# A change to a kernel

A Trainium2 kernel in Tile for eight cores. Each change is traced through the code before it is run; then its result is given, and at the end why.

## The inputs

From the reference program:

~~~python
kernel_name = 'mk_recurrent_d1_jaxref_r4_57ef6a'
~~~

The reference program's inputs, by name, type and shape, before any split over the cores:

~~~text
L0_attn_x: bfloat16 [4, 1024, 256]
L0_attn_Wq: bfloat16 [256, 1024]
L0_attn_bq: bfloat16 [1024]
L0_attn_Wkv: bfloat16 [256, 256]
L0_attn_bkv: bfloat16 [256]
L0_attn_Wo: bfloat16 [1024, 256]
L0_ffn_router_w: bfloat16 [256, 8]
L0_ffn_router_b: bfloat16 [8]
L0_ffn_w1: bfloat16 [8, 256, 1024]
L0_ffn_b1: bfloat16 [8, 1024]
L0_ffn_w2: bfloat16 [8, 1024, 256]
L0_ffn_b2: bfloat16 [8, 256]
~~~

## The kernel

This version passes the check below.

~~~python
import math
import ml_dtypes
import numpy as np
import concourse.bass as bass
import concourse.tile as tile
from concourse import libnrt, mybir
dt = mybir.dt
AF = mybir.ActivationFunctionType
ALU = mybir.AluOpType
AX = mybir.AxisListType
BF, F16, F32, I32, U32 = dt.bfloat16, dt.float16, dt.float32, dt.int32, dt.uint32
T, D, H, HD, E, FF = 1024, 256, 8, 128, 8, 1024
NB = T // 128
CAP = 512
SCALE = 1.0 / math.sqrt(HD)
NEG = -1.0e30
def input_shard_spec():
    return {"L0_attn_x": (("core_a", "core_b"), None, None)}
def _tables():
    pos = np.arange(T, dtype=np.float32)[:, None]
    inv = np.exp(-math.log(10000.0) * np.arange(0, HD, 2, dtype=np.float32) / HD).astype(np.float32)
    ang = pos * inv[None, :]
    pe = np.zeros((T, HD), np.float32)
    pe[:, 0::2] = np.sin(ang)
    pe[:, 1::2] = np.cos(ang)
    blk = pe.reshape(NB, 64, 2, HD).transpose(0, 2, 1, 3)
    pe_k = np.ascontiguousarray(blk.reshape(T, HD).T).astype(np.float16)
    pe_q = np.stack([np.ascontiguousarray(blk[:, h].reshape(512, HD).T) for h in range(2)]).astype(np.float16)
    r = np.arange(64)
    ktok = (2 * r[None, :] + np.arange(2)[:, None]).reshape(128)
    mask = np.zeros((2, 128, 192), np.float32)
    for h in range(2):
        m = np.where(ktok[None, :] > (2 * r + h)[:, None], NEG, 0.0)
        mask[h, :, 0:128] = np.concatenate([m, m])
        mask[h, :, 128:192] = np.where(m.T < 0, 0.0, 1.0)
    return pe_k, pe_q, mask.astype(ml_dtypes.bfloat16)
def kernel(tc, ins, outs):
    nc = tc.nc
    out = outs[0]
    x = ins["L0_attn_x"]
    pid = nc.partition_id()
    half = pid % 2
    pe_k_np, pe_q_np, mask_np = _tables()
    pe_k_d = nc.inline_tensor(pe_k_np, name="pe_k_table")
    pe_q_d = nc.inline_tensor(pe_q_np, name="pe_q_table")
    mask_d = nc.inline_tensor(mask_np, name="mask_table")
    with (
        tc.sbuf_pool(name="const", bufs=1) as cp,
        tc.sbuf_pool(name="work", bufs=2) as wp,
        tc.tile_pool(name="dr", bufs=1, space=bass.MemoryType.DRAM) as dp,
        tc.psum_pool(name="ps_v", bufs=3) as ps_v,
        tc.psum_pool(name="ps_t", bufs=1) as ps_t,
    ):
        V = nc.vector
        ps_s_cm = tc.psum_pool(name="ps_s", bufs=2)
        ps_s = ps_s_cm.__enter__()
        xk = cp.tile([128, NB, D], BF, name="xk", tag="ba")
        xv = x[0].rearrange("(g j r s) d -> g s r j d", g=2, r=64, s=2)
        for g in (1, 0):
            for s in range(2):
                eng = nc.sync if s == 0 else nc.scalar
                eng.dma_start(out=xk[64 * s:64 * s + 64, 4 * g:4 * g + 4, :], in_=xv[g, s])
        vec = cp.tile([128, 128], BF, name="vec")
        V.memset(vec[:], 0.0)
        wact = cp.tile([128, 1], F32, name="wact")
        V.memset(wact[:], 0.0)
        nc.scalar.activation(wact[:], wact[:], AF.Exp)
        wkv = cp.tile([128, 2, 256], BF, name="wkv")
        nc.sync.dma_start(out=wkv[:], in_=ins["L0_attn_Wkv"][:, :].rearrange("(k p) n -> p k n", p=128))
        wq = cp.tile([128, 2, 1024], BF, name="wq", tag="bb")
        nc.sync.dma_start(out=wq[:], in_=ins["L0_attn_Wq"][:, :].rearrange("(k p) n -> p k n", p=128))
        nc.scalar.dma_start(out=vec[0:8, :], in_=ins["L0_attn_bq"][:].rearrange("(a b) -> a b", b=128))
        nc.scalar.dma_start(out=vec[8:10, :], in_=ins["L0_attn_bkv"][:].rearrange("(a b) -> a b", b=128))
        nc.scalar.dma_start(out=vec[10:74, :], in_=ins["L0_ffn_b1"][:, :].rearrange("e (a b) -> (e a) b", b=128))
        nc.scalar.dma_start(out=vec[74:90, :], in_=ins["L0_ffn_b2"][:, :].rearrange("e (a b) -> (e a) b", b=128))
        peq = cp.tile([128, 512], F16, name="peq")
        nc.sync.dma_start(out=peq[:], in_=pe_q_d[bass.ds(half, 1)].rearrange("s p n -> (s p) n"))
        pek = cp.tile([128, T], F16, name="pek")
        nc.sync.dma_start(out=pek[:], in_=pe_k_d[:, :])
        maskb = cp.tile([128, 192], BF, name="maskb")
        nc.sync.dma_start(out=maskb[:], in_=mask_d[bass.ds(half, 1)].rearrange("s p n -> (s p) n"))
        bvb = cp.tile([128, HD], BF, name="bvb")
        nc.sync.dma_start(out=bvb[:], in_=ins["L0_attn_bkv"][HD:2 * HD].partition_broadcast(128))
        wo = cp.tile([128, H, D], BF, name="wo")
        w1 = cp.tile([128, E, 2, FF], BF, name="w1")
        w2 = cp.tile([128, E, 8, D], BF, name="w2")
        xo = cp.tile([128, 4, D], BF, name="xo")
        nc.sync.dma_start(out=xo[:], in_=x[0].rearrange("(t p s) d -> s p t d", p=128, s=2)[bass.ds(half, 1)].rearrange("s p t d -> (s p) t d"))
        rw = cp.tile([128, 2, E], BF, name="rw")
        nc.sync.dma_start(out=rw[:], in_=ins["L0_ffn_router_w"][:, :].rearrange("(k p) e -> p k e", p=128))
        rb = cp.tile([128, E], BF, name="rb")
        nc.sync.dma_start(out=rb[:], in_=ins["L0_ffn_router_b"][:].partition_broadcast(128))
        for e in range(E):
            nc.sync.dma_start(out=w1[:, e], in_=ins["L0_ffn_w1"][e].rearrange("(k p) n -> p k n", p=128))
            nc.sync.dma_start(out=w2[:, e], in_=ins["L0_ffn_w2"][e].rearrange("(c p) n -> p c n", p=128))
        nc.sync.dma_start(out=wo[:], in_=ins["L0_attn_Wo"][:, :].rearrange("(h p) n -> p h n", p=128))
        warm = cp.tile([128, 512], BF, name="warm")
        V.memset(warm[:], 0.0)
        wps0 = ps_t.tile([128, 512], F32, name="wps0", tag="pt")
        for i in range(21):
            nc.tensor.matmul(wps0[:], lhsT=warm[:, 0:128], rhs=warm[:], start=True, stop=True)
        mhalf = cp.tile([128, 12], F32, name="mhalf")
        nc.gpsimd.memset(mhalf[:], -0.5)
        id16 = cp.tile([128, 128], F16, name="id16")
        nc.gpsimd.memset(id16[:], 1.0)
        nc.gpsimd.affine_select(out=id16[:], in_=id16[:], pattern=[[-1, 128]], compare_op=ALU.is_equal, fill=0.0, base=0, channel_multiplier=1)
        idb = cp.tile([128, 128], BF, name="idb")
        V.tensor_copy(out=idb[:], in_=id16[:])
        ones = cp.tile([128, 128], BF, name="ones")
        nc.gpsimd.memset(ones[:], 1.0)
        mv = cp.tile([128, 12, 2], F32, name="mv")
        rstd = cp.tile([128, 12], F32, name="rstd")
        nmr = cp.tile([128, 12], F32, name="nmr")
        xn = cp.tile([128, NB, D], F16, name="xn", tag="bc")
        xno = cp.tile([128, 4, D], BF, name="xno")
        xnT = cp.tile([128, 2, T], F16, name="xnT", tag="bd")
        kT = cp.tile([128, T], F16, name="kT")
        v = cp.tile([128, NB, HD + 1], BF, name="v")
        nc.gpsimd.memset(v[:, :, HD:HD + 1], 1.0)
        vt = cp.tile([128, 128], F32, name="vt")
        q16 = cp.tile([128, NB, H, 64], F16, name="q16")
        h64 = half * 64
        ANCHOR = {}
        def behind(ins, key):
            if key in ANCHOR:
                tc.add_manual_dep(ins.ins, ANCHOR[key].ins.name, mybir.DependencyInfo(mybir.DependencyClass.NoSync, mybir.DependencyReason.DATA), reason="keeps the queue free for the first scores")
        def ln_stats(src, base):
            sts = []
            for j in range(4):
                st = wp.tile([128, 6], F32, name="st", bufs=4)
                behind(V.bn_stats(out=st[:], in_=src[:, j, :]), "dve")
                sts.append(st)
                if j:
                    V.bn_aggr(out=mv[:, base + j - 1, :], in_=sts[j - 1][:])
            V.bn_aggr(out=mv[:, base + 3, :], in_=sts[3][:])
            ve = wp.tile([128, 4], F32, name="ve")
            V.tensor_scalar(out=ve[:], in0=mv[:, base:base + 4, 1], scalar1=1e-5, scalar2=None, op0=ALU.add)
            nc.gpsimd.tensor_tensor(out=rstd[:, base:base + 4], in0=ve[:], in1=mhalf[:, base:base + 4], op=ALU.pow)
        def ln_apply(src, dst, base, eng=V, js=range(4)):
            for j in js:
                eng.tensor_scalar(out=dst[:, j, :], in0=src[:, j, :], scalar1=mv[:, base + j, 0:1], scalar2=rstd[:, base + j:base + j + 1], op0=ALU.subtract, op1=ALU.mult)
        def ln_mixed(g):
            b = 4 * g
            V.scalar_tensor_tensor(out=nmr[:, b:b + 4], in0=mv[:, b:b + 4, 0], scalar=-1.0, in1=rstd[:, b:b + 4], op0=ALU.mult, op1=ALU.mult)
            for j in (b + 2, b + 3):
                nc.scalar.activation(xn[:, j, :], xk[:, j, :], AF.Identity, scale=rstd[:, j:j + 1], bias=nmr[:, j:j + 1])
            ln_apply(xk[:, b:b + 4, :], xn[:, b:b + 4, :], b, V, (0, 1))
        def xn_transpose(g):
            tp = ps_v.tile([128, 2, 512], F16, name="tp", tag="pv")
            for j in (0, 1, 2, 3):
                for k in range(2):
                    nc.tensor.transpose(tp[:, k, 128 * j:128 * j + 128], xn[:, 4 * g + j, 128 * k:128 * k + 128], id16[:])
            for k in range(2):
                eng = V.tensor_copy if k == 0 else nc.scalar.copy
                eng(xnT[:, k, 512 * g:512 * g + 512], tp[:, k, :])
        def kproj(g):
            kp = ps_v.tile([128, 512], F32, name="kp", tag="pv")
            for k in range(2):
                nc.tensor.matmul(kp[:], lhsT=wkv[:, k, 0:128], rhs=xnT[:, k, 512 * g:512 * g + 512], start=(k == 0), stop=(k == 1))
            V.scalar_tensor_tensor(out=kT[:, 512 * g:512 * g + 512], in0=kp[:], scalar=vt[:, 8:9], in1=pek[:, 512 * g:512 * g + 512], op0=ALU.add, op1=ALU.add)
        def qproj(g, h2, pool, tag, acts):
            qp = pool.tile([128, 2, 512 if tag == "sp" else 256], F32, name="qp", tag=tag)
            for a in range(2):
                hd = 2 * h2 + a
                act = hd in acts
                qv = qp[:, a, 0:256].rearrange("p (m c) -> p m c", c=64)
                for k in range(2):
                    mm = nc.tensor.matmul(qv, lhsT=wq[:, k, 128 * hd:128 * hd + 128], rhs=xnT[:, k, 512 * g:512 * g + 512].rearrange("p (m c) -> p m c", c=128)[:, :, bass.ds(h64, 64)], start=(k == 0), stop=(k == 1 and not act))
                if act:
                    mm = nc.tensor.matmul(qp[:, a, 0:256], lhsT=id16[:], rhs=peq[:, 256 * g:256 * g + 256], start=False, stop=True)
            last = {"pe": mm}
            for a in range(2):
                hd = 2 * h2 + a
                qv = qp[:, a, 0:256].rearrange("p (m c) -> p m c", c=64)
                if hd in acts:
                    last["act"] = nc.scalar.activation(q16[:, 4 * g:4 * g + 4, hd, :], qv, AF.Identity, bias=vt[:, hd:hd + 1])
                else:
                    last["dve"] = V.scalar_tensor_tensor(out=q16[:, 4 * g:4 * g + 4, hd, :], in0=qv, scalar=vt[:, hd:hd + 1], in1=peq[:, 256 * g:256 * g + 256].rearrange("p (m c) -> p m c", c=64), op0=ALU.add, op1=ALU.add)
            return last
        def vproj(g):
            vp = ps_v.tile([128, 4, 128], F32, name="vp", tag="pv")
            for j in range(4):
                for k in range(2):
                    nc.tensor.matmul(vp[:, j, :], lhsT=xnT[:, k, 512 * g + 128 * j:512 * g + 128 * j + 128], rhs=wkv[:, k, 128:256], start=(k == 0), stop=(k == 1))
            V.tensor_tensor(out=v[:, 4 * g:4 * g + 4, 0:HD], in0=vp[:], in1=bvb[:].unsqueeze(1).to_broadcast([128, 4, HD]), op=ALU.add)
        with tc.manual_schedule():
            ln_stats(xk[:, 4:8, :], 4)
            ln_stats(xk[:, 0:4, :], 0)
            ln_mixed(1)
            xn_transpose(1)
            ln_mixed(0)
            vps = ps_t.tile([128, 128], BF, name="vps", tag="pt")
            nc.tensor.transpose(vps[:], vec[:], idb[:])
            V.tensor_copy(out=vt[:], in_=vps[:])
            kproj(1)
            qproj(1, 0, ps_s, "sp", (0, 1))
            qproj(1, 1, ps_s, "sp", (3,))
            xn_transpose(0)
            qproj(1, 2, ps_v, "pv", (5,))
            kproj(0)
            ANCHOR.update(qproj(1, 3, ps_t, "pt", (6,)))
        maskT = cp.tile([128, H, 64], BF, name="maskT")
        nc.gpsimd.tensor_copy(out=maskT[:], in_=maskb[:, 128:192].unsqueeze(1).to_broadcast([128, H, 64]))
        aT = cp.tile([128, H, NB, 64], BF, name="aT")
        s_sb = cp.tile([128, 4, D], BF, name="s_sb")
        rcall = cp.tile([128, 7, 4], F32, name="rcall")
        negc = cp.tile([128, 1], F32, name="negc")
        steps = []
        for m in range(NB - 1, 0, -1):
            js = [m] + list(range(m))
            for i in range(0, m + 1, 2):
                steps.append((m, js[i:i + 2]))
        sidx = {m: [i for i, st_ in enumerate(steps) if st_[0] == m] for m in range(1, NB)}
        pts, pvs = {}, {}
        def scores(i):
            m, js = steps[i]
            sp = ps_s.tile([128, 2, 512], F32, name="sp")
            qv = q16[:, m, :, :].rearrange("p a c -> p (a c)")
            for a, j in enumerate(js):
                nc.tensor.matmul(sp[:, a, :], lhsT=kT[:, 128 * j:128 * j + 128], rhs=qv, start=True, stop=True)
            if i == 0:
                cm = cp.tile([128, 1], BF, name="cm")
                V.tensor_reduce(out=cm[:], in_=sp[:, 1, :], op=ALU.max, axis=AX.X)
                cps = ps_t.tile([128, 1], F32, name="cps", tag="pt")
                nc.tensor.matmul(cps[:], lhsT=ones[:], rhs=cm[:], start=True, stop=True)
                V.tensor_scalar(out=negc[:], in0=cps[:], scalar1=-1.06 * SCALE / 128.0, scalar2=None, op0=ALU.mult)
            p0 = 2 * (i - sidx[m][0])
            if p0 == 0:
                pts[m] = wp.tile([128, NB, 512], BF, name="pt", tag="hh")
            n = len(js)
            nc.scalar.activation(pts[m][:, p0:p0 + n, :], sp[:, 0:n, :], AF.Exp, bias=negc[:, 0:1], scale=SCALE)
            if p0 == 0:
                V.tensor_tensor(out=pts[m][:, 0, :], in0=pts[m][:, 0, :], in1=maskT[:].rearrange("p a c -> p (a c)"), op=ALU.mult)
        def values(m, u):
            p = u // 2
            if u % 2 == 0:
                pvs[m, p] = ps_v.tile([128, 2, HD + 1], F32, name=f"pv{p}", tag="pv")
            pv = pvs[m, p]
            for j in list(range(m)) + [m]:
                pos = 0 if j == m else j + 1
                nc.tensor.matmul(pv[:, u % 2, :], lhsT=pts[m][:, pos, 128 * u:128 * u + 128], rhs=v[:, j, :], start=(j == 0), stop=(j == m))
            if u % 2 == 1:
                rc = rcall[:, m - 1, 2 * p:2 * p + 2]
                V.reciprocal(out=rc, in_=pv[:, :, HD])
                an = wp.tile([128, 2, HD], BF, name=f"an{p}", bufs=2)
                V.tensor_tensor(out=an[:], in0=pv[:, :, 0:HD], in1=rc.unsqueeze(2).to_broadcast([128, 2, HD]), op=ALU.mult)
                ans.setdefault(m, []).append(an)
        ans = {}
        def flush(m):
            tp = ps_t.tile([128, 4, 128], BF, name="atp", tag="pt")
            for u in range(4):
                nc.tensor.transpose(tp[:, u, :], ans[m][u // 2][:, u % 2, :], idb[:])
            V.tensor_copy(out=aT[:, :, m, :], in_=tp[:].rearrange("p u (h c) -> p (u h) c", h=2))
        def exact_v0(pT):
            ap_ = ps_v.tile([128, H, 64], F32, name="ap_", tag="pv")
            nc.tensor.matmul(ap_[:].rearrange("p h c -> p (h c)"), lhsT=v[:, 0, 0:HD], rhs=pT[:, 0, :], start=True, stop=True)
            V.tensor_copy(out=aT[:, :, 0, :], in_=ap_[:])
        FB = {}
        def first_block(stage):
            if stage == 0:
                sp = ps_v.tile([128, 4, 128], F32, name="sp0", tag="pv")
                for u in range(4):
                    nc.tensor.matmul(sp[:, u, :], lhsT=q16[:, 0, 2 * u:2 * u + 2, :].rearrange("p a c -> p (a c)"), rhs=kT[:, 0:128], start=True, stop=False)
                    nc.tensor.matmul(sp[:, u, :], lhsT=idb[:], rhs=maskb[:, 0:128], start=False, stop=True)
                nm = cp.tile([128, 4], F32, name="nm0")
                V.tensor_reduce(out=nm[:], in_=sp[:], op=ALU.max, axis=AX.X, negate=True)
                V.tensor_scalar(out=nm[:], in0=nm[:], scalar1=SCALE, scalar2=None, op0=ALU.mult)
                pr = FB["pr"] = cp.tile([128, 4, 128], F16, name="pr0")
                sm = FB["sm"] = cp.tile([128, 4], F32, name="sm0")
                for u in range(4):
                    nc.scalar.activation(pr[:, u, :], sp[:, u, :], AF.Exp, bias=nm[:, u:u + 1], scale=SCALE, accum_out=sm[:, u:u + 1])
            elif stage == 1:
                pr, sm = FB["pr"], FB["sm"]
                rc = cp.tile([128, 4], F32, name="rc0")
                V.reciprocal(out=rc[:], in_=sm[:])
                V.tensor_tensor(out=pr[:], in0=pr[:], in1=rc[:].unsqueeze(2).to_broadcast([128, 4, 128]), op=ALU.mult)
            elif stage == 2:
                tp = ps_v.tile([128, 4, 128], F16, name="ptp0", tag="pv")
                for u in range(4):
                    nc.tensor.transpose(tp[:, u, :], FB["pr"][:, u, :], id16[:])
                V.tensor_copy(out=pT0[:, 0, :], in_=tp[:].rearrange("p u c -> p (u c)"))
            else:
                exact_v0(pT0)
        def attn_exact_all():
            pT = cp.tile([128, NB, 512], F16, name="pT", tag="cs")
            slide = cp.tile([128, 15, 128], BF, name="slide", tag="bd")
            nc.gpsimd.memset(slide[:, 0:7, :], 0.0)
            nc.gpsimd.tensor_copy(out=slide[:, 7, :], in_=maskb[:, 0:128])
            nc.gpsimd.memset(slide[:, 8:15, :], NEG)
            sv = slide[:].rearrange("p b c -> p (b c)")
            with tc.For_i(1, NB) as m:
                for hp in range(4):
                    sps = []
                    mx2 = wp.tile([128, 2], F32, name="mx2")
                    for a in range(2):
                        sp = P["h"].tile([128, 512], F32, name="spx", tag="hp")
                        lhsT = q16[:, bass.ds(m, 1), 2 * hp:2 * hp + 2, :].rearrange("p m a c -> p (m a c)")
                        nc.tensor.matmul(sp[:], lhsT=lhsT, rhs=kT[:, 512 * a:512 * a + 512], start=True, stop=False)
                        nc.tensor.matmul(sp[:], lhsT=idb[:], rhs=sv[:, bass.ds((7 - m) * 128 + 512 * a, 512)], start=False, stop=True)
                        V.tensor_reduce(out=mx2[:, a:a + 1], in_=sp[:], op=ALU.max, axis=AX.X)
                        sps.append(sp)
                    nm = wp.tile([128, 1], F32, name="nm")
                    V.tensor_reduce(out=nm[:], in_=mx2[:], op=ALU.max, axis=AX.X, negate=True)
                    V.tensor_scalar(out=nm[:], in0=nm[:], scalar1=SCALE, scalar2=None, op0=ALU.mult)
                    pr = wp.tile([128, T], F16, name="pr", tag="a1", bufs=1)
                    sm = wp.tile([128, 2], F32, name="sm")
                    for a in range(2):
                        nc.scalar.activation(pr[:, 512 * a:512 * a + 512], sps[a][:], AF.Exp, bias=nm[:, 0:1], scale=SCALE, accum_out=sm[:, a:a + 1])
                    rc = wp.tile([128, 1], F32, name="rc")
                    V.tensor_reduce(out=rc[:], in_=sm[:], op=ALU.add, axis=AX.X)
                    V.reciprocal(out=rc[:], in_=rc[:])
                    V.tensor_scalar(out=pr[:], in0=pr[:], scalar1=rc[:, 0:1], scalar2=None, op0=ALU.mult)
                    tp = ps_t.tile([128, NB, 128], F16, name="ptp", tag="pt")
                    for j in range(NB):
                        nc.tensor.transpose(tp[:, j, :], pr[:, 128 * j:128 * j + 128], id16[:])
                    V.tensor_copy(out=pT[:, :, 128 * hp:128 * hp + 128], in_=tp[:])
                ap_ = ps_v.tile([128, 512], F32, name="apx", tag="pv")
                for j in range(NB):
                    nc.tensor.matmul(ap_[:], lhsT=v[:, j, 0:HD], rhs=pT[:, j, :], start=(j == 0), stop=(j == NB - 1))
                V.tensor_copy(out=aT[:, :, bass.ds(m, 1), :].rearrange("p h m c -> p h (m c)"), in_=ap_[:].rearrange("p (h c) -> p h c", c=64))
        S4 = [128, 4, E]
        R = {}
        def router_a():
            R["tri"] = tri = cp.tile([128, 128], BF, name="tri")
            nc.gpsimd.affine_select(out=tri[:], in_=ones[:], pattern=[[1, 128]], compare_op=ALU.is_gt, fill=0.0, base=0, channel_multiplier=-1)
            R["io8"] = io8 = cp.tile([128, E], F32, name="io8")
            nc.gpsimd.iota(io8[:], pattern=[[1, E]], base=0, channel_multiplier=0, allow_small_or_imprecise_dtypes=True)
            R["iot"] = iot = cp.tile([128, T], F16, name="iot")
            nc.gpsimd.iota(iot[:], pattern=[[1, T]], base=0, channel_multiplier=0, allow_small_or_imprecise_dtypes=True)
            ln_stats(xo[:], 8)
            op_ = ps_v.tile([128, 2, 512], BF, name="op_", tag="pv")
            for t in range(4):
                for k in range(2):
                    behind(nc.tensor.transpose(op_[:, k, 128 * t:128 * t + 128], xo[:, t, 128 * k:128 * k + 128], idb[:]), "pe")
            xoT = cp.tile([128, 2, 512], BF, name="xoT", tag="fin")
            nc.scalar.copy(xoT[:], op_[:])
            rp = ps_v.tile([128, 5, E], F32, name="rp", tag="pv")
            for k in range(2):
                nc.tensor.matmul(rp[:, 4, :], lhsT=ones[:], rhs=rw[:, k, :], start=(k == 0), stop=(k == 1))
            for t in range(4):
                for k in range(2):
                    nc.tensor.matmul(rp[:, t, :], lhsT=xoT[:, k, 128 * t:128 * t + 128], rhs=rw[:, k, :], start=(k == 0), stop=(k == 1))
            rs_ = cp.tile([128, 5, E], F32, name="rs_")
            V.tensor_copy(out=rs_[:], in_=rp[:])
            lg = cp.tile(S4, F32, name="lg")
            tmp = cp.tile(S4, F32, name="tmp")
            V.tensor_tensor(out=tmp[:], in0=rs_[:, 4:5, :].to_broadcast(S4), in1=mv[:, 8:12, 0:1].to_broadcast(S4), op=ALU.mult)
            V.tensor_tensor(out=lg[:], in0=rs_[:, 0:4, :], in1=tmp[:], op=ALU.subtract)
            V.tensor_tensor(out=lg[:], in0=lg[:], in1=rstd[:, 8:12].unsqueeze(2).to_broadcast(S4), op=ALU.mult)
            V.tensor_tensor(out=lg[:], in0=lg[:], in1=rb[:].unsqueeze(1).to_broadcast(S4), op=ALU.add)
            R["mx"] = mx = cp.tile([128, 4, 8], F32, name="mx")
            ix = cp.tile([128, 4, 8], U32, name="ix")
            for t in range(4):
                V.max(out=mx[:, t, :], in_=lg[:, t, :])
                V.max_index(out=ix[:, t, :], in_max=mx[:, t, :], in_values=lg[:, t, :])
            ixf = cp.tile([128, 4, 2], F32, name="ixf")
            V.tensor_copy(out=ixf[:], in_=ix[:, :, 0:2])
            R["oh"] = oh = [cp.tile(S4, F32, name=f"oh{i}") for i in range(2)]
            for i in range(2):
                V.tensor_tensor(out=oh[i][:], in0=io8[:].unsqueeze(1).to_broadcast(S4), in1=ixf[:, :, i:i + 1].to_broadcast(S4), op=ALU.is_equal)
            R["keep"] = keep = cp.tile(S4, BF, name="keep")
            V.tensor_tensor(out=keep[:], in0=oh[0][:], in1=oh[1][:], op=ALU.add)
            ln_apply(xo[:], xno[:], 8, nc.gpsimd)
        def router_b():
            keep, oh, tri = R["keep"], R["oh"], R["tri"]
            cpz = ps_v.tile([128, 5, E], F32, name="cpz", tag="pv")
            for t in range(4):
                for u in range(t):
                    nc.tensor.matmul(cpz[:, t, :], lhsT=ones[:], rhs=keep[:, u, :], start=(u == 0), stop=False)
                nc.tensor.matmul(cpz[:, t, :], lhsT=tri[:], rhs=keep[:, t, :], start=(t == 0), stop=True)
            for t in range(4):
                nc.tensor.matmul(cpz[:, 4, :], lhsT=ones[:], rhs=keep[:, t, :], start=(t == 0), stop=(t == 3))
            sc = [cp.tile([128, 16], F32, name=f"sc{i}") for i in range(4)]
            for i in range(4):
                nc.gpsimd.memset(sc[i][:], 0.0)
            V.tensor_copy(out=sc[0][:, 8:16], in_=cpz[:, 4, :])
            for i in range(3):
                V.tensor_tensor(out=sc[i + 1][:, 8:16], in0=sc[i][:, 8:16], in1=sc[i][:, 8 - (1 << i):16 - (1 << i)], op=ALU.add)
            R["ni"] = ni = cp.tile([128, 16], I32, name="ni")
            base = sc[3][:, 7:15]
            pos = cp.tile(S4, F32, name="pos")
            V.tensor_tensor(out=pos[:], in0=cpz[:, 0:4, :], in1=base.unsqueeze(1).to_broadcast(S4), op=ALU.add)
            R["pf"], R["si"] = [], []
            for i in range(2):
                V.tensor_tensor(out=oh[i][:], in0=oh[i][:], in1=pos[:], op=ALU.mult)
                pf = cp.tile([128, 4], F32, name=f"pf{i}")
                V.tensor_reduce(out=pf[:], in_=oh[i][:], op=ALU.add, axis=AX.X)
                si = cp.tile([128, 4], U32, name=f"si{i}")
                V.tensor_copy(out=si[:], in_=pf[:])
                R["pf"].append(pf)
                R["si"].append(si)
            sent = []
            for t in range(4):
                for i in range(2):
                    d = nc.gpsimd.indirect_dma_start(out=xdr[:, :], out_offset=bass.IndirectOffsetOnAxis(ap=R["si"][i][:, t:t + 1], axis=0), in_=xno[:, t, :], in_offset=None)
                    for p in sent:
                        tc.declare_no_dep(d.ins, p.ins, reason="the slots of all scatters are distinct rows")
                    sent.append(d)
            for i in range(2):
                nc.gpsimd.memset(yTe[i][:], 0.0)
            nc.gpsimd.memset(xsT[:, :, T:], 0.0)
            V.tensor_scalar(out=ni[:, 0:8], in0=sc[0][:, 8:16], scalar1=1.0, scalar2=None, op0=ALU.max)
            V.tensor_copy(out=ni[:, 8:16], in_=base)
            R["xg"] = xg = cp.tile([128, 8, D], BF, name="xg", tag="ba")
            rd = nc.sync.dma_start(out=xg[:], in_=xdr[:, :].rearrange("(c p) d -> p c d", p=128))
            for p in sent:
                tc.add_manual_dep(rd.ins, p.ins.name, mybir.DependencyInfo(mybir.DependencyClass.Sync, mybir.DependencyReason.DATA), reason="reads the rows of every scatter")
            mx = R["mx"]
            gd = cp.tile([128, 4], F32, name="gd")
            V.tensor_tensor(out=gd[:], in0=mx[:, :, 1], in1=mx[:, :, 0], op=ALU.subtract)
            ge = cp.tile([128, 4], F32, name="ge")
            nc.scalar.activation(ge[:], gd[:], AF.Exp)
            R["g"] = g = [cp.tile([128, 4], F32, name=f"g{i}") for i in range(2)]
            V.tensor_scalar(out=g[0][:], in0=ge[:], scalar1=1.0, scalar2=None, op0=ALU.add)
            V.reciprocal(out=g[0][:], in_=g[0][:])
            V.tensor_tensor(out=g[1][:], in0=g[0][:], in1=ge[:], op=ALU.mult)
        ct = cp.tile([128, 4, T], F16, name="ct", tag="ct")
        CS = {}
        def gate_rows(t):
            a1 = wp.tile([128, T], F16, name="a1", bufs=1)
            V.tensor_scalar(out=ct[:, t, :], in0=R["iot"][:], scalar1=R["pf"][0][:, t:t + 1], scalar2=R["g"][0][:, t:t + 1], op0=ALU.is_equal, op1=ALU.mult)
            V.tensor_scalar(out=a1[:], in0=R["iot"][:], scalar1=R["pf"][1][:, t:t + 1], scalar2=R["g"][1][:, t:t + 1], op0=ALU.is_equal, op1=ALU.mult)
            V.tensor_tensor(out=ct[:, t, :], in0=ct[:, t, :], in1=a1[:], op=ALU.add)
        def gate_cols(i):
            if i == 0:
                CS["cs"] = cp.tile([128, 8, 4, 128], F16, name="cs", tag="cs")
            cs = CS["cs"]
            tp = ps_v.tile([128, 2, 4, 128], F16, name="ctp", tag="pv")
            for a in range(2):
                for t in range(4):
                    nc.tensor.transpose(tp[:, a, t, :], ct[:, t, 256 * i + 128 * a:256 * i + 128 * a + 128], id16[:])
            V.tensor_copy(out=cs[:, 2 * i:2 * i + 2], in_=tp[:])
        xsT = cp.tile([128, 2, T + CAP], BF, name="xsT")
        yT = cp.tile([128, 2, T + CAP], BF, name="yT")
        def dispatch(i):
            tp = ps_v.tile([128, 2, 512], BF, name="xtp", tag="pv")
            for k in range(2):
                for c in range(4):
                    nc.tensor.transpose(tp[:, k, 128 * c:128 * c + 128], R["xg"][:, 4 * i + c, 128 * k:128 * k + 128], idb[:])
            for k in range(2):
                eng = V.tensor_copy if k == 0 else nc.scalar.copy
                eng(xsT[:, k, 512 * i:512 * i + 512], tp[:, k, :])
        engs = {"pe": nc.tensor, "act": nc.scalar, "dve": nc.vector}
        ET = {"pe": mybir.EngineType.PE, "act": mybir.EngineType.Activation, "dve": mybir.EngineType.DVE}
        regs, bases = {}, {}
        def load_counts():
            why = "counts are clamped to at least 1 and at most 512 tokens route to one expert"
            _, cv = nc.values_load_multi_w_load_instructions(R["ni"][0:1, 0:8], engines=list(ET.values()), min_val=1, max_val=CAP, skip_runtime_bounds_check_because=why)
            _, bv = nc.values_load_multi_w_load_instructions(R["ni"][0:1, 8:16], engines=list(ET.values()) + [mybir.EngineType.Pool], min_val=0, max_val=T, skip_runtime_bounds_check_because="prefix sums of the counts, which add up to 1024")
            for nm, eng in engs.items():
                for e0 in (0, 4):
                    rr_ = [eng.shape_register(e0 + i) for i in range(4)]
                    eng.move_shape(rr_, [[(1, cv[e0 + i])] for i in range(4)])
                    for i in range(4):
                        regs[nm, e0 + i] = rr_[i]
            for e in range(E):
                bases[e] = bv[e]
        def dyn(ap, nm, e):
            return ap.shape_from_register(regs[nm, e])
        hhs, xss, P = {}, {}, {}
        yTe = [cp.tile([128, 2, CAP], BF, name=f"yTe{i}") for i in range(2)]
        def up(e, c2):
            if c2 == 0:
                hhs[e] = wp.tile([128, 8, CAP], BF, name="hh", tag="hh")
                xss[e] = wp.tile([128, 2, CAP], BF, name="xs", bufs=3)
                eng = nc.gpsimd if e > 1 else V
                eng.tensor_copy(out=xss[e][:], in_=xsT[:, :, bass.ds(bases[e], CAP)])
            hh = hhs[e]
            for a in range(2):
                c = 2 * c2 + a
                hp = P["h"].tile([128, CAP], F32, name="hp", tag="hp")
                for k in range(2):
                    nc.tensor.matmul(dyn(hp[:], "pe", e), lhsT=w1[:, e, k, 128 * c:128 * c + 128], rhs=dyn(xss[e][:, k, :], "pe", e), start=(k == 0), stop=(k == 1))
                b = vt[:, 10 + 8 * e + c:11 + 8 * e + c]
                if a == 0:
                    nc.scalar.activation(dyn(hh[:, c, :], "act", e), dyn(hp[:], "act", e), AF.Relu, bias=b)
                else:
                    V.tensor_scalar(out=dyn(hh[:, c, :], "dve", e), in0=dyn(hp[:], "dve", e), scalar1=b, scalar2=0.0, op0=ALU.add, op1=ALU.max)
        yps = {}
        def down(e, k, hf):
            if hf == 0:
                yps[e, k] = ps_v.tile([128, CAP], F32, name="yp", tag="pv")
            yp = yps[e, k]
            for c in range(4 * hf, 4 * hf + 4):
                nc.tensor.matmul(dyn(yp[:], "pe", e), lhsT=w2[:, e, c, 128 * k:128 * k + 128], rhs=dyn(hhs[e][:, c, :], "pe", e), start=(c == 0), stop=(c == 7))
            if hf == 1:
                b = vt[:, 74 + 2 * e + k:75 + 2 * e + k]
                if k == 0:
                    nc.scalar.activation(dyn(yTe[e % 2][:, k, :], "act", e), dyn(yp[:], "act", e), AF.Identity, bias=b)
                else:
                    V.tensor_scalar(out=dyn(yTe[e % 2][:, k, :], "dve", e), in0=dyn(yp[:], "dve", e), scalar1=b, scalar2=None, op0=ALU.add)
                    V.tensor_copy(out=yT[:, :, bass.ds(bases[e], CAP)], in_=yTe[e % 2][:])
        xdr = dp.tile([T, D], BF, name="xdr")
        for i in sidx[7]:
            scores(i)
            if i == 1:
                vproj(0)
                router_a()
            if i == 2:
                for h2 in range(4):
                    qproj(0, h2, ps_v, "pv", ())
                vproj(1)
        pT0 = cp.tile([128, 1, 512], F16, name="pT0")
        for m in range(NB - 1, 0, -1):
            nxt = list(sidx[m - 1]) if m > 1 else []
            for u in range(4):
                if nxt and (u == 0 or len(nxt) >= 4 - u):
                    scores(nxt.pop(0))
                values(m, u)
                if u == 1 and m + 1 in ans:
                    flush(m + 1)
                if m == 7 and u == 0:
                    router_b()
                if m == 6 and u < 2:
                    first_block(u)
                if 2 <= m <= 5 and u == 2:
                    gate_rows(5 - m)
                if m == 5 and u < 2:
                    first_block(2 + u)
            for i in nxt:
                scores(i)
        flush(1)
        load_counts()
        rr = cp.tile([128, 2], F32, name="rr")
        rcv = rcall[:].rearrange("p m u -> p (m u)")
        V.tensor_reduce(out=rr[:, 0:1], in_=rcv, op=ALU.min, axis=AX.X)
        V.tensor_reduce(out=rr[:, 1:2], in_=rcv, op=ALU.max, axis=AX.X)
        okt = cp.tile([128, 2], F32, name="okt")
        V.tensor_scalar(out=okt[:, 0:1], in0=rr[:, 0:1], scalar1=1e-35, scalar2=None, op0=ALU.is_ge)
        V.tensor_scalar(out=okt[:, 1:2], in0=rr[:, 1:2], scalar1=1e25, scalar2=None, op0=ALU.is_le)
        okb = cp.tile([128, 1], BF, name="okb")
        V.tensor_tensor(out=okb[:], in0=okt[:, 0:1], in1=okt[:, 1:2], op=ALU.mult)
        okp = ps_t.tile([128, 1], F32, name="okp", tag="pt")
        nc.tensor.matmul(okp[:], lhsT=ones[:], rhs=okb[:], start=True, stop=True)
        bad = cp.tile([128, 1], I32, name="bad")
        V.tensor_scalar(out=bad[:], in0=okp[:], scalar1=127.5, scalar2=None, op0=ALU.is_lt)
        def proj(t):
            wps = ps_v.tile([128, D], F32, name="wps", tag="pv")
            for hd in range(H):
                nc.tensor.matmul(wps[:], lhsT=aT[:, hd, 2 * t:2 * t + 2, :].rearrange("p m c -> p (m c)"), rhs=wo[:, hd, :], start=(hd == 0), stop=(hd == H - 1))
            nc.scalar.mul(s_sb[:, t, :], wps[:], 0.5)
        ps_s_cm.__exit__(None, None, None)
        ps_h_cm = tc.psum_pool(name="ps_h", bufs=4)
        P["h"] = ps_h_cm.__enter__()
        dispatch(0)
        dispatch(1)
        for c2 in range(4):
            up(0, c2)
        for e in range(E):
            for c2 in range(4):
                if e + 1 < E:
                    up(e + 1, c2)
                down(e, c2 // 2, c2 % 2)
            if e == 1:
                flag = nc.values_load(bad[0:1, 0:1], min_val=0, max_val=1)
                with tc.If(flag > 0, preferred_fallthrough_block=False):
                    attn_exact_all()
            if 2 <= e < 5:
                proj(5 - e)
            if e >= 4:
                gate_cols(e - 4)
            if e == 6:
                recv = [cp.tile([128, 8, D], BF, name=f"recv{t}", tag="b"+"abcd"[t]) for t in range(4)]
                for r in recv:
                    nc.gpsimd.memset(r[:], 0.0)
        proj(0)
        yr = cp.tile([128, 8, D], BF, name="yr")
        for i in range(4):
            tp = ps_v.tile([128, 2, D], BF, name="ytp", tag="pv")
            for a in range(2):
                for k in range(2):
                    nc.tensor.transpose(tp[:, a, 128 * k:128 * k + 128], yT[:, k, 256 * i + 128 * a:256 * i + 128 * a + 128], idb[:])
            if i % 2 == 0:
                V.tensor_copy(out=yr[:, 2 * i:2 * i + 2, :], in_=tp[:])
            else:
                nc.scalar.copy(yr[:, 2 * i:2 * i + 2, :], tp[:])
        fin = cp.tile([128, 4, D], BF, name="fin", tag="fin")
        ov = out[:, :, :].rearrange("b (t p s) d -> t p b (s d)", t=4, s=2)
        for t in (3, 2, 1, 0):
            o2 = P["h"].tile([128, D], F32, name="o2", tag="hp")
            o = o2[:]
            for c in range(8):
                nc.tensor.matmul(o, lhsT=CS["cs"][:, c, t, :], rhs=yr[:, c, :], start=(c == 0), stop=(c == 7))
            th = wp.tile([128, D], F32, name="th")
            nc.scalar.activation(th[:], o, AF.Tanh, scale=0.5)
            u = wp.tile([128, D], F32, name="u")
            V.scalar_tensor_tensor(out=u[:], in0=th[:], scalar=1.0, in1=o, op0=ALU.add, op1=ALU.mult)
            V.tensor_tensor(out=u[:], in0=u[:], in1=s_sb[:, t, :], op=ALU.mult)
            V.tensor_tensor(out=fin[:, t, :], in0=u[:], in1=xo[:, t, :], op=ALU.add)
        with tc.collective(replica_groups=[list(range(8))], shared_outs=[r[:] for r in recv], sems=4) as cc:
            for arm in tc.SwitchCoreId([mybir.EngineType.Pool], n=256):
                rank = arm.logical % 8
                phys = [libnrt.logical_to_physical_core_id(arm.logical - rank + r, arm.node_id_4, trn_type="TRN2") for r in range(8)]
                masks = [libnrt.get_dma_mask_from_physical(p, phys[0]) for p in phys]
                root = libnrt.PhysicalAddress.from_phys(phys[0])
                for t in (3, 2, 1, 0):
                    cc.remote_dma(recv[t][:, rank, :], fin[:, t, :], remote_sem=cc.sems[t], pid=root.pnc, routing_id=root.rid, dma_engine_mask=masks[rank])
                if rank == 0:
                    for t in (3, 2, 1, 0):
                        cc.wait_inc(cc.sems[t], sum(m.bit_count() for m in masks), acquire=[recv[t][:]])
        for t in (3, 2, 1, 0):
            nc.sync.dma_start(out=ov[t], in_=recv[t][:].rearrange("p (b s) d -> p b (s d)", s=2))
        ps_h_cm.__exit__(None, None, None)
~~~

## The check

Each version is built for the chip and then run in the instruction-level simulator with its race detector on. The run must end, and the outputs must be finite and agree with the reference within bounds. A version can fail by a data race, a semaphore race, a deadlock, NaN or inf, wrong values, a read of memory that it has not written, or a refusal by the build. The simulator fills memory that was never written with NaN and refuses most reads of bytes that still belong to an earlier tile. Tile gives a tile its slot at its first write; tiles of one tag take their slots in the order in which the code first writes them, while other ready work may be reordered; a deadlock over slots is found when the kernel is built.

## Change 1, to the kernel above

~~~diff
--- before.py
+++ after.py
@@ -14,6 +14,7 @@
 CAP = 512
 SCALE = 1.0 / math.sqrt(HD)
 NEG = -1.0e30
+ROW = D + 6
 def input_shard_spec():
     return {"L0_attn_x": (("core_a", "core_b"), None, None)}
 def _tables():
@@ -112,7 +113,10 @@
         rstd = cp.tile([128, 12], F32, name="rstd")
         nmr = cp.tile([128, 12], F32, name="nmr")
         xn = cp.tile([128, NB, D], F16, name="xn", tag="bc")
-        xno = cp.tile([128, 4, D], BF, name="xno")
+        xno = cp.tile([128, 4, ROW], BF, name="xno")
+        xnof = xno[:, :, D:ROW].bitcast(F32)
+        iot = cp.tile([128, 512], F16, name="iot")
+        slot = cp.tile([128, NB], F32, name="slot")
         xnT = cp.tile([128, 2, T], F16, name="xnT", tag="bd")
         kT = cp.tile([128, T], F16, name="kT")
         v = cp.tile([128, NB, HD + 1], BF, name="v")
@@ -302,7 +306,7 @@
                     nm = wp.tile([128, 1], F32, name="nm")
                     V.tensor_reduce(out=nm[:], in_=mx2[:], op=ALU.max, axis=AX.X, negate=True)
                     V.tensor_scalar(out=nm[:], in0=nm[:], scalar1=SCALE, scalar2=None, op0=ALU.mult)
-                    pr = wp.tile([128, T], F16, name="pr", tag="a1", bufs=1)
+                    pr = wp.tile([128, T], F16, name="pr", bufs=1)
                     sm = wp.tile([128, 2], F32, name="sm")
                     for a in range(2):
                         nc.scalar.activation(pr[:, 512 * a:512 * a + 512], sps[a][:], AF.Exp, bias=nm[:, 0:1], scale=SCALE, accum_out=sm[:, a:a + 1])
@@ -325,8 +329,9 @@
             nc.gpsimd.affine_select(out=tri[:], in_=ones[:], pattern=[[1, 128]], compare_op=ALU.is_gt, fill=0.0, base=0, channel_multiplier=-1)
             R["io8"] = io8 = cp.tile([128, E], F32, name="io8")
             nc.gpsimd.iota(io8[:], pattern=[[1, E]], base=0, channel_multiplier=0, allow_small_or_imprecise_dtypes=True)
-            R["iot"] = iot = cp.tile([128, T], F16, name="iot")
-            nc.gpsimd.iota(iot[:], pattern=[[1, T]], base=0, channel_multiplier=0, allow_small_or_imprecise_dtypes=True)
+            nc.gpsimd.iota(iot[:], pattern=[[1, 512]], base=0, channel_multiplier=0, allow_small_or_imprecise_dtypes=True)
+            nc.gpsimd.iota(slot[:], pattern=[[128, NB]], base=0, channel_multiplier=1, allow_small_or_imprecise_dtypes=True)
+            nc.gpsimd.iota(xnof[:, :, 2], pattern=[[128, 4]], base=0, channel_multiplier=1, allow_small_or_imprecise_dtypes=True)
             ln_stats(xo[:], 8)
             op_ = ps_v.tile([128, 2, 512], BF, name="op_", tag="pv")
             for t in range(4):
@@ -360,7 +365,8 @@
                 V.tensor_tensor(out=oh[i][:], in0=io8[:].unsqueeze(1).to_broadcast(S4), in1=ixf[:, :, i:i + 1].to_broadcast(S4), op=ALU.is_equal)
             R["keep"] = keep = cp.tile(S4, BF, name="keep")
             V.tensor_tensor(out=keep[:], in0=oh[0][:], in1=oh[1][:], op=ALU.add)
-            ln_apply(xo[:], xno[:], 8, nc.gpsimd)
+            V.tensor_tensor(out=xnof[:, :, 1], in0=mx[:, :, 1], in1=mx[:, :, 0], op=ALU.subtract)
+            ln_apply(xo[:], xno[:, :, 0:D], 8, nc.gpsimd)
         def router_b():
             keep, oh, tri = R["keep"], R["oh"], R["tri"]
             cpz = ps_v.tile([128, 5, E], F32, name="cpz", tag="pv")
@@ -380,14 +386,13 @@
             base = sc[3][:, 7:15]
             pos = cp.tile(S4, F32, name="pos")
             V.tensor_tensor(out=pos[:], in0=cpz[:, 0:4, :], in1=base.unsqueeze(1).to_broadcast(S4), op=ALU.add)
-            R["pf"], R["si"] = [], []
+            R["si"] = []
             for i in range(2):
                 V.tensor_tensor(out=oh[i][:], in0=oh[i][:], in1=pos[:], op=ALU.mult)
-                pf = cp.tile([128, 4], F32, name=f"pf{i}")
-                V.tensor_reduce(out=pf[:], in_=oh[i][:], op=ALU.add, axis=AX.X)
+                pf = xnof[:, :, 0] if i == 0 else cp.tile([128, 4], F32, name="pf1")[:]
+                V.tensor_reduce(out=pf, in_=oh[i][:], op=ALU.add, axis=AX.X)
                 si = cp.tile([128, 4], U32, name=f"si{i}")
-                V.tensor_copy(out=si[:], in_=pf[:])
-                R["pf"].append(pf)
+                V.tensor_copy(out=si[:], in_=pf)
                 R["si"].append(si)
             sent = []
             for t in range(4):
@@ -401,35 +406,30 @@
             nc.gpsimd.memset(xsT[:, :, T:], 0.0)
             V.tensor_scalar(out=ni[:, 0:8], in0=sc[0][:, 8:16], scalar1=1.0, scalar2=None, op0=ALU.max)
             V.tensor_copy(out=ni[:, 8:16], in_=base)
-            R["xg"] = xg = cp.tile([128, 8, D], BF, name="xg", tag="ba")
+            R["xg"] = xg = cp.tile([128, 8, ROW], BF, name="xg")
             rd = nc.sync.dma_start(out=xg[:], in_=xdr[:, :].rearrange("(c p) d -> p c d", p=128))
             for p in sent:
                 tc.add_manual_dep(rd.ins, p.ins.name, mybir.DependencyInfo(mybir.DependencyClass.Sync, mybir.DependencyReason.DATA), reason="reads the rows of every scatter")
-            mx = R["mx"]
-            gd = cp.tile([128, 4], F32, name="gd")
-            V.tensor_tensor(out=gd[:], in0=mx[:, :, 1], in1=mx[:, :, 0], op=ALU.subtract)
-            ge = cp.tile([128, 4], F32, name="ge")
-            nc.scalar.activation(ge[:], gd[:], AF.Exp)
-            R["g"] = g = [cp.tile([128, 4], F32, name=f"g{i}") for i in range(2)]
-            V.tensor_scalar(out=g[0][:], in0=ge[:], scalar1=1.0, scalar2=None, op0=ALU.add)
-            V.reciprocal(out=g[0][:], in_=g[0][:])
-            V.tensor_tensor(out=g[1][:], in0=g[0][:], in1=ge[:], op=ALU.mult)
-        ct = cp.tile([128, 4, T], F16, name="ct", tag="ct")
         CS = {}
-        def gate_rows(t):
-            a1 = wp.tile([128, T], F16, name="a1", bufs=1)
-            V.tensor_scalar(out=ct[:, t, :], in0=R["iot"][:], scalar1=R["pf"][0][:, t:t + 1], scalar2=R["g"][0][:, t:t + 1], op0=ALU.is_equal, op1=ALU.mult)
-            V.tensor_scalar(out=a1[:], in0=R["iot"][:], scalar1=R["pf"][1][:, t:t + 1], scalar2=R["g"][1][:, t:t + 1], op0=ALU.is_equal, op1=ALU.mult)
-            V.tensor_tensor(out=ct[:, t, :], in0=ct[:, t, :], in1=a1[:], op=ALU.add)
-        def gate_cols(i):
-            if i == 0:
-                CS["cs"] = cp.tile([128, 8, 4, 128], F16, name="cs", tag="cs")
-            cs = CS["cs"]
-            tp = ps_v.tile([128, 2, 4, 128], F16, name="ctp", tag="pv")
-            for a in range(2):
-                for t in range(4):
-                    nc.tensor.transpose(tp[:, a, t, :], ct[:, t, 256 * i + 128 * a:256 * i + 128 * a + 128], id16[:])
-            V.tensor_copy(out=cs[:, 2 * i:2 * i + 2], in_=tp[:])
+        def gates():
+            xgf = R["xg"][:, :, D:ROW].bitcast(F32)
+            first = cp.tile([128, NB], F32, name="first")
+            V.tensor_tensor(out=first[:], in0=xgf[:, :, 0], in1=slot[:], op=ALU.is_equal)
+            ge = cp.tile([128, NB], F32, name="ge")
+            nc.scalar.activation(ge[:], xgf[:, :, 1], AF.Exp)
+            rs = cp.tile([128, NB], F32, name="rs")
+            V.tensor_scalar(out=rs[:], in0=ge[:], scalar1=1.0, scalar2=None, op0=ALU.add)
+            V.reciprocal(out=rs[:], in_=rs[:])
+            gt = cp.tile([128, NB], F32, name="gt")
+            V.tensor_tensor(out=gt[:], in0=first[:], in1=ge[:], op=ALU.mult)
+            V.tensor_tensor(out=gt[:], in0=first[:], in1=gt[:], op=ALU.subtract)
+            V.tensor_tensor(out=gt[:], in0=gt[:], in1=ge[:], op=ALU.add)
+            V.tensor_tensor(out=gt[:], in0=gt[:], in1=rs[:], op=ALU.mult)
+            R["gt"], R["tok"] = gt, xgf[:, :, 2]
+        def gate_cols(c):
+            if c == 0:
+                CS["cs"] = cp.tile([128, NB, 4, 128], F16, name="cs", tag="cs")
+            V.tensor_scalar(out=CS["cs"][:, c].rearrange("p t c -> p (t c)"), in0=iot[:], scalar1=R["tok"][:, c:c + 1], scalar2=R["gt"][:, c:c + 1], op0=ALU.is_equal, op1=ALU.mult)
         xsT = cp.tile([128, 2, T + CAP], BF, name="xsT")
         yT = cp.tile([128, 2, T + CAP], BF, name="yT")
         def dispatch(i):
@@ -490,7 +490,7 @@
                 else:
                     V.tensor_scalar(out=dyn(yTe[e % 2][:, k, :], "dve", e), in0=dyn(yp[:], "dve", e), scalar1=b, scalar2=None, op0=ALU.add)
                     V.tensor_copy(out=yT[:, :, bass.ds(bases[e], CAP)], in_=yTe[e % 2][:])
-        xdr = dp.tile([T, D], BF, name="xdr")
+        xdr = dp.tile([T, ROW], BF, name="xdr")
         for i in sidx[7]:
             scores(i)
             if i == 1:
@@ -513,8 +513,6 @@
                     router_b()
                 if m == 6 and u < 2:
                     first_block(u)
-                if 2 <= m <= 5 and u == 2:
-                    gate_rows(5 - m)
                 if m == 5 and u < 2:
                     first_block(2 + u)
             for i in nxt:
@@ -557,8 +555,11 @@
                     attn_exact_all()
             if 2 <= e < 5:
                 proj(5 - e)
-            if e >= 4:
-                gate_cols(e - 4)
+            if e == 2:
+                gates()
+            if e >= 3 and e < 7:
+                gate_cols(2 * e - 6)
+                gate_cols(2 * e - 5)
             if e == 6:
                 recv = [cp.tile([128, 8, D], BF, name=f"recv{t}", tag="b"+"abcd"[t]) for t in range(4)]
                 for r in recv:
~~~

### Trace

1. The hunks in diff order.
   - `ROW = D + 6` makes 262 bf16 elements.
   - `xno` grows to `[128, 4, ROW]`, with an fp32 view `xnof`. `iot` (F16, 512) and `slot` (F32, 8) become top-level tiles.
   - `pr` in the fallback leaves tag "a1" and uses its own.
   - `router_a` fills `iot`, `slot` and `xnof[:, :, 2]` by iota, then writes `xnof[:, :, 1]`. `ln_apply` gets `xno[:, :, 0:D]`.
   - `router_b` puts the first slot into `xnof[:, :, 0]`. `R["pf"]` and the gate arithmetic go, and `xg` leaves tag "ba" with width ROW.
   - `ct`, `gate_rows` and the PE version of `gate_cols` go. `gates` and a VectorE `gate_cols` come in.
   - `xdr` becomes `[T, ROW]`.
   - The call sites move to e == 2 and e = 3..6.

2. Is the fp32 view aligned? A row of `xno` is 262 × 2 = 524 bytes, and the view starts at byte 512. For t = 0, 1, 3 the starts are 512, 1036 and 2084, all multiples of 4, given a 4-byte tile start. The row step is 131 fp32 words and the inner count is 3. In `xg`, c = 7 starts at 3668 + 512 = 4180, which divides by 4. The Trainium skill's SBUF page asks only for a start at a multiple of the element size, and every start meets that.

3. Is every byte of a scattered row written under some name before the scatter? Columns 0..255 come from `ln_apply(xo[:], xno[:, :, 0:D], 8, nc.gpsimd)` for j = 0..3. Words 1 and 2 come from the subtract and the iota in `router_a`. Word 0 comes from `V.tensor_reduce(out=pf, ...)` with i == 0. Both passes of the i loop finish in the text before `sent = []`, and the scatter reads `xno[:, t, :]`, the same tile. Tile derives the waits on the GpSimd and VectorE writers from the accesses. No byte is missing.

4. Does the scatter still address rows properly? `xdr[:, :]` has row step 262, matching the 262-element source, and the offsets remain slot indices on axis 0. There are 512 tokens of this half, two slots each, and an exclusive prefix plus expert base, so slots 0..1023 are each hit once. All 1024 rows are written. The read into `xg` takes row 128c + p and keeps the manual Sync dependency on all eight scatters. The scatters have distinct rows, as their `declare_no_dep` states. Nothing in this path became unordered.

5. Do the tokens and slots agree? `iota(xnof[:, :, 2], pattern=[[128, 4]], channel_multiplier=1)` gives 128t + p, the layout of `xo[:, t]`. `slot` is 128c + p, the row layout of `xg`. For slot 0 (c = 0, p = 0), a first choice has word 0 equal to 0.0 and `slot` 0.0, so `first` = 1. A second choice's word 0 names another slot, so `first` = 0. For the last row, c = 7 and p = 127 give 1023 on both sides. All are exact in fp32.

6. Is the gate algebra right? The old code gave g0 = 1/(1+ge) and g1 = ge/(1+ge), with ge = exp(mx1 − mx0). The new `gt` goes first·ge, then first − first·ge, then + ge, then × rs. With first = 1 and ge = 0.5: 0.5, 0.5, 1.0, 0.667 = g0. With first = 0: 0, 0, 0.5, 0.333 = g1. The difference is at most 0, so exp stays within 1.

7. Does `cs` keep its meaning? The reader uses `CS["cs"][:, c, t, :]` as lhsT with slots on partitions and tokens on columns. The new write compares 0..511 in `iot` with the row's token; column 128t + q is token q of block t, so the layout matches. F16 holds 0..511 exactly. `scalar1` and `scalar2` are both fp32 `[128, 1]` SBUF operands, as the Vector page's same-dtype rule needs. In `gates`, two-tensor operands all start on partition 0.

8. Are all eight columns filled, and is the slot of "cs" free? The calls run e = 3: c = 0, 1; e = 4: 2, 3; e = 5: 4, 5; e = 6: 6, 7. The guard stops e = 7. `gates()` at e = 2 precedes them. Tag "cs" is first taken by `pT` in the If at e == 1, then by `cs` at e = 3; both are 8192 bytes per partition. The final product reads after the loop. No cycle arises.

9. Does taking `xg` out of "ba" break `recv[0]`? The tag now goes from `xk`, 4096 bytes and last read in the layer norm, to `recv0`, 4096 bytes. No later reader of `xk` stands in the code, and `xg` with 4192 bytes has its own space. Its consumers `dispatch` and `gates` need no release. The remaining "bb", "bc" and "bd" orders are untouched.

10. Is there space? Gone are `ct` at 8192 bytes and half of `iot` at 1024. Added are `xg` at about 4.2 KiB, `xno` at 48 bytes and small tiles. `pr` replaces `a1` at 2048 bytes. The total falls. PSUM loses the `ctp` user and gains none.

11. Are removed names still read? `R["pf"]`, `R["g"]`, `R["iot"]` and `ct` had users only in the removed functions. `mx` is local in `router_a` when the new subtract uses it. `ones`, `id16` and `idb` keep their writers. Closed.

12. Can the packed words upset a finiteness check? The low half of the fp32 difference, viewed as bf16, has exponent bits all ones about once in 256 values, so roughly two of 512 tokens carry such a pattern. Only the DMAs touch these bytes as bf16, with no cast; every compute read is through the fp32 view, and `dispatch` reads `128 * k:128 * k + 128`, k < 2, ending at column 256. No arithmetic sees the pattern. Whether a copy's bf16 view is tested for NaN is not shown.

13. The weighing: no fault follows from the printed lines. The riskiest new access is the fp32 payload carried in bf16 rows, closed by the unconverted copies and the `bitcast(F32)` reads, with a remaining doubt about step 12. The forecast is a pass, with E as the main alternative.

Verdict before the run: it passes the check (chance of passing: 75 in 100).

### Result

The version produced NaN or inf.

~~~text
concourse.bass_interp.WorkerFailure: Worker process crashed during simulation: 1 (exit code 1), 2 (exit code 1), 3 (exit code 1), 5 (exit code 1), 6 (exit code 1), 7 (exit code 1), 8 (exit code 1)
Worker 1 raised bass_rust.NonfiniteError: xno_207 has 1 nan elements, 0.0029818702290076333%
(The other workers' errors are in this exception's `raised`, and on stderr.)
~~~

## Trying a fix

Step 12 names the pattern and leaves its test open. Worker 1's one NaN at 0.00298187% is 1 of 128 × 262 elements: the scatter's bf16 source `xno[:, t, :]`. `xnof[:, :, 1]` supplies it. Source, `xdr` and `xg` need fp32 DMA views, which keep every bit.

~~~diff
--- before.py
+++ after.py
@@ -398,5 +398,5 @@
             for t in range(4):
                 for i in range(2):
-                    d = nc.gpsimd.indirect_dma_start(out=xdr[:, :], out_offset=bass.IndirectOffsetOnAxis(ap=R["si"][i][:, t:t + 1], axis=0), in_=xno[:, t, :], in_offset=None)
+                    d = nc.gpsimd.indirect_dma_start(out=xdr[:, :], out_offset=bass.IndirectOffsetOnAxis(ap=R["si"][i][:, t:t + 1], axis=0), in_=xno[:, t, :].bitcast(F32), in_offset=None)
                     for p in sent:
                         tc.declare_no_dep(d.ins, p.ins, reason="the slots of all scatters are distinct rows")
@@ -408,5 +408,5 @@
             V.tensor_copy(out=ni[:, 8:16], in_=base)
             R["xg"] = xg = cp.tile([128, 8, ROW], BF, name="xg")
-            rd = nc.sync.dma_start(out=xg[:], in_=xdr[:, :].rearrange("(c p) d -> p c d", p=128))
+            rd = nc.sync.dma_start(out=xg[:].bitcast(F32), in_=xdr[:, :].rearrange("(c p) d -> p c d", p=128))
             for p in sent:
                 tc.add_manual_dep(rd.ins, p.ins.name, mybir.DependencyInfo(mybir.DependencyClass.Sync, mybir.DependencyReason.DATA), reason="reads the rows of every scatter")
@@ -491,5 +491,5 @@
                     V.tensor_scalar(out=dyn(yTe[e % 2][:, k, :], "dve", e), in0=dyn(yp[:], "dve", e), scalar1=b, scalar2=None, op0=ALU.add)
                     V.tensor_copy(out=yT[:, :, bass.ds(bases[e], CAP)], in_=yTe[e % 2][:])
-        xdr = dp.tile([T, ROW], BF, name="xdr")
+        xdr = dp.tile([T, ROW // 2], F32, name="xdr")
         for i in sidx[7]:
             scores(i)
~~~

Each row becomes 131 fp32 words, still 524 bytes. In the first 128 words the upper bf16 value supplies the exponent and is finite, so every word is finite; the last three words are finite payload. Both DMAs then keep one dtype and cast nothing, and `dispatch` reads only columns below 256 as bf16. Space is unchanged. The remaining risks are the bitcast of whole tiles in a DMA and a later fault in `gates` that the crash hid. Chance of passing: 85 in 100.

The patched version passed the check.

The run confirms that typing the scatter's source, `xdr` and the load into `xg` as F32 is enough for this check; the patched version was not run on a chip. The same 524 bytes per row move to the same places, so the patch only quiets the check. It adds no order and gives up no part of the change. The three hunks ran together, so none is proven alone.

## Why change 1 failed

The rule that fits the message and the run is that the simulator tests a DMA's source in the dtype of its access; no printed line states it. Before the change `xno` held 256 normalized bf16 values per row, and the gate difference stood in an fp32 tile that no DMA read.

On a chip the same-dtype DMA only copies bytes (the Trainium skill lists a plain copy as memcpy and a cast as a separate feature), so only the checker objects; not run there.

The trace in hindsight. Step 12 found the pattern and then played it down: "No arithmetic sees the pattern." Its last sentence left open whether a copy's bf16 view is tested for NaN. Step 13 then called the access "closed by the unconverted copies and the `bitcast(F32)` reads", which is the false step, and kept E as an alternative only.

The check's text speaks of outputs being finite, but it also lists "NaN or inf" among the failures without limiting it to the outputs, so a DMA's source was not excluded. Step 12's own rate, about two of 512 tokens per core, made a hit on at least one of eight cores nearly certain, so the doubt was about the checker alone and deserved more weight than a pass at 75.

The claims in steps 2, 4, 6, 8 and 10 about alignment, row coverage, gate algebra, the "cs" tag and space agree with the code, except that step 10's 4.2 KiB for `xg` should be 4192 bytes, or 4.1 KiB, which does not change its conclusion.

To carry over. When fp32 words are packed into a bf16 tile through `bitcast`, check every access that covers those words, DMAs included, in the dtype it is declared with: arbitrary fp32 low halves read as bf16 can be NaN to the checker though no bytes are wrong.
